# A change to a kernel

A Trainium2 kernel in raw Bass. Each change is traced through the code before it is run; then its result is given, and at the end why.

## The inputs

From the reference program:

~~~python
kernel_name = 'mk_perceiver_d2_seqx_r8_e2c65c'
~~~

The reference program's inputs, by name, type and shape:

~~~text
x: float32 [4, 128, 128]
ctx_1024: float32 [4, 2048, 128]
L0_xattn_Wq: float32 [128, 128]
L0_xattn_bq: float32 [128]
L0_xattn_Wk: float32 [128, 128]
L0_xattn_bk: float32 [128]
L0_xattn_Wv: float32 [128, 128]
L0_xattn_bv: float32 [128]
L0_xattn_Wo: float32 [128, 128]
L0_xattn_bo: float32 [128]
L0_attn_W_in: float32 [128, 512]
L0_attn_conv_w: float32 [256, 1, 4]
L0_attn_conv_b: float32 [256]
L0_attn_W_x: float32 [256, 40]
L0_attn_W_dt: float32 [8, 256]
L0_attn_b_dt: float32 [256]
L0_attn_A_log: float32 [256, 16]
L0_attn_D: float32 [256]
L0_attn_W_out: float32 [256, 128]
L0_ffn_w_gate: float32 [512, 128]
L0_ffn_w_up: float32 [512, 128]
L0_ffn_w_down: float32 [128, 512]
L1_xattn_Wg: float32 [128, 128]
L1_xattn_bg: float32 [128]
L1_xattn_Wo: float32 [128, 128]
L1_xattn_bo: float32 [128]
L1_attn_w_qkv: float32 [384, 128]
L1_attn_w_proj: float32 [128, 128]
L1_attn_b_proj: float32 [128]
L1_attn_rel_bias_table: float32 [32, 16]
L1_ffn_W1: float32 [512, 128]
L1_ffn_b1: float32 [512]
L1_ffn_W2: float32 [128, 512]
L1_ffn_b2: float32 [128]
~~~

## The kernel

This version passes the check below. Parts that the changes do not touch are left out, as marked.

~~~python
from contextlib import ExitStack
import concourse.bass as bass
from concourse import mybir
ALU = mybir.AluOpType
ACT = mybir.ActivationFunctionType
F32 = mybir.dt.float32
BF16 = mybir.dt.bfloat16
AX = mybir.AxisListType.X
P = 128
NB = 4
D = 128
T = NB * P
NH, HD = 16, 8
HG = 4
NG = NH // HG
KEYS = 2048
NC = KEYS // P
DH = 2
NS = 16
DTR = 8
CONV = 4
INNER = 512
IC = INNER // P
NDA = 4
NBUCKET = 32
# ... lines 26 to 28 left out
ROUND = 12582912.0
INV255 = 1.0 / 255.0
INV127 = 1.0 / 127.0
BC = 2 * NS
# ... lines 33 to 39 stand in the diff
ROWS = ["bo0", "bo1", "b_proj", "b2"]
LAG = 2
RING = 5
VALUES, SCALE, PROJECT, ADD, RSTD, NORM, TURN = 6, 7, 7, 8, 8, 9, 10
BY_HAND = 2
def due(t, stage):
    b = (t - stage) // NG
    return b if (t - stage) % NG == 0 and 0 <= b < NB else None
def in_loop(ph, t, stage):
    return due(t, stage) is not None and (ph == 0 or due(t, stage) < BY_HAND)
STEPS = NG * (NB - 1) + TURN + 1, 4 * NB
BY_PE = (4, 5, 7, 8, 9, 11, 12, 13, 15)
BY_B = tuple(n for n in range(NS) if n not in BY_PE)
C_GROUPS = [(0, 1), (1, 2), (2, 5), (5, 8), (8, 12), (12, NS)]
# ... lines 54 to 56 left out
FILLS = {"early_in": 24, "ctx_in": 3, "queries": 5, "bc_parts": 16, "loop": 12, "swiglu_in": 32, "gates": 7, "gates_rest": 4, "gated_in": 13}
SSM_GROUPS = [(0, 2, [(1, 0), (1, 2 * P)], (0, 0)), (2, 3, [(2, 0), (2, P)], (2, 2 * P)),
              (3, 4, [(3, 0), (5, 0)], (4, 0))]
def places(fields):
    at, out = 0, {}
    for name, width in fields:
        out[name] = (at, at + width)
        at += width
    return out, at
def two_layers(nc, early, cols, late, rows, ctx_T, taps, ctx, out):
    st = ExitStack()
    with st:
        def sb(name, shape, dt=F32):
            return st.enter_context(nc.sbuf_tensor(name, shape, dt))
# ... lines 71 to 73 left out
        co, n_cols = places(COLS)
        la, n_late = places(LATE)
        early_sb = sb("early_sb", [P, n_early])
        cols_sb = sb("cols_sb", [P, n_cols])
        late_sb = sb("late_sb", [P, n_late])
        rows_sb = sb("rows_sb", [P, len(ROWS), D])
        def E(name):
            return early_sb[:, ea[name][0]:ea[name][1]]
        def C(name, i=0, n=1):
            return cols_sb[:, co[name][0] + i:co[name][0] + i + n]
# ... lines 84 to 87 left out
        ident = E("ident")
        ctx_T_sb = sb("ctx_T_sb", [P, NB, NC, P])
        ctx_sb = sb("ctx_sb", [P, NB, NC, D])
        bias_vec = sb("bias_vec", [NH, 2 * P])
        REL = 2 * P - 1
        bias_dram = nc.dram_tensor("bias_scratch", (NH, P * (REL + 2)), F32)
        X = [E("x").rearrange("p (b d) -> p b d", b=NB)]
        X += [sb(f"x{i}", [P, NB, D])[:, :, :] for i in range(1, 7)]
        xb = sb("xb", [P, NB, D])
# ... lines 97 to 100 left out
        xn = sb("xn", [P, NB, D])
        xn_T = sb("xn_T", [P, T])
        ones = sb("ones", [P, P])
        eps_col = sb("eps_col", [P, 1])
# ... lines 105 to 111 stand in the diff
        diff = sb("diff", [P, 4, HG, P])
        ones_heads = sb("ones_heads", [P, HG, HG, HD])
        ln_sum = sb("ln_sum", [P, P])
# ... lines 115 to 117 left out
        used = {}
        def turn(branch, shape, dt=F32, at=None):
            size = 1
            for n in shape:
                size *= n
            words = size if dt == F32 else size // 2
            at = used.get(branch, 0) if at is None else at
            used[branch] = at + words
            assert used[branch] <= REGION, (branch, used[branch])
            flat = region[:, at:at + words]
            if dt != F32:
                flat = flat.bitcast(dt)
            if len(shape) == 1:
                return flat
# ... lines 132 to 138 stand in the diff
        delta = turn("ssm", [DH, T])
        du = turn("ssm", [DH, T])
        a_neg = sb("a_neg", [P, DH, NS])
        loop_at = used["ssm"]
        w_tap = turn("ssm", [CONV, DH * P])
        xn_pad = turn("ssm", [NB, CONV - 1 + P])
        used["ssm"] = loop_at + 4 * T
        sp = turn("ssm", [DH, 3, T])
        bc_rest = turn("ssm", [T])
        dt_low = turn("ssm", [T])
        bc_f32 = dt_low[0:BC, :]
        state = turn("ssm", [3, T], at=loop_at)
        read = turn("ssm", [3, T])
        skip = turn("skip", [DH, P], at=loop_at + 12 * T)
        y2 = turn("ssm", [DH, T])
        du_T = turn("ssm", [NB, DH, P])
        du_B = turn("ssm", [2, NB, DH, P])
        c_region = turn("ssm", [3, T])
        b_tok = sb("b_tok", [P, NB, NS])
        c_own = sb("c_own", [P, 2, T])
        c_dram = nc.dram_tensor("c_scratch", (NS, T), F32)
# ... lines 160 to 163 left out
        q_heads = turn("heads", [HG, T], at=8960)
        probs_T = turn("heads", [2 * NG, HG, P])
# ... lines 166 to 214 left out
        bank = [st.enter_context(nc.psum_tensor(f"bank{i}", [P, 512], F32)) for i in range(8)]
        def spread_bank(n):
            return BY_B.index(n) % 2 * 2
        def c_rows(n):
# ... lines 219 to 222 left out
            if n < 8:
                return (xn_T[:, :], k_T[:, :], xb[:, :, :].rearrange("p b d -> p (b d)"))[n - 5]
            if n < 12:
                return diff[:, n - 8].rearrange("p h k -> p (h k)")
# ... lines 227 to 230 left out
        def c_group(n):
            return next(i for i, (n0, n1) in enumerate(C_GROUPS) if n0 <= n < n1)
        def drives_before(k):
            return k - DH * sum(n < k // DH for n in BY_PE)
        def step_bank(w):
            return bank[w % (4 * NB) % RING]
        def late_proj(b):
            return bank[b - 1][:, 0:P]
        def turned_xn(n, b):
            if n == 2 and b >= 2:
                return bank[7][:, 3 * P:4 * P]
            at = bank[[7 - b % 2 * 4, 7, 5 + b % 2, 7 if b == 3 else b][n]]
            return at[:, b * P:b * P + P]
        def turned_hq(b):
            return bank[5 + b % 2][:, 0:256].bitcast(BF16)
        def down_at(b):
            return (bank[0][:, 0:D], bank[7][:, 0:D], bank[7][:, 3 * P:4 * P], bank[6][:, 3 * P:4 * P])[b]
        def queries_at(b):
# ... lines 249 to 261 stand in the diff
            hid hq hqT hqT_sb down g_ps g_sb g_scores c_gate_ps c_gate row_max shift p2 p2T p2T_sb mix mix_sb
            fin ext ext_ps ext_row rng z_inv z_out xnT_all xq8 hid_ps hid_sb h_round h_clip h_q h_q_last down8""".split()
        S = {n: sem("s_" + n) for n in names}
        ctx_T_in = [sem(f"s_ctx_T_in{b}") for b in range(NB)]
        ctx_T_rest_in = sem("s_ctx_T_rest_in")
        ctx_in = [sem(f"s_ctx_in{b}") for b in range(NB)]
        c_in = [sem(f"s_c_in{i}") for i in range(len(C_GROUPS))]
        def done(ins, name):
            return ins.then_inc(S[name], 1)
        block = st.enter_context(nc.Block())
# ... lines 272 to 282 stand in the diff
            sp_.dma_start(w_tap[:, :, :].rearrange("p j c -> p (j c)"), taps.partition_broadcast(P)).then_inc(S["taps_in"], 16)
            for b in range(NB):
                sp_.dma_start(ctx_sb[:, b, :, :], ctx[b].rearrange("(p r) d -> p r d", r=NC)).then_inc(ctx_in[b], 16)
            sp_.wait_ge(S["bc_f32"], 1)
            sp_.dma_start(c_dram.ap(), bc_f32[NS:BC, :]).then_inc(S["c_out"], 16)
            sp_.wait_ge(S["c_out"], 16)
            for n in range(NS):
                sp_.dma_start(c_rows(n), bass.AP(c_dram, n * T, [[0, P], [1, T]])).then_inc(c_in[c_group(n)], 16)
            sp_.wait_ge(S["bias_sb"], 1)
            sp_.wait_ge(S["state"], 2)
            skewed = bass.AP(bias_dram, 0, [[P * (REL + 2), NH], [REL + 2, P], [1, REL]])
            sp_.dma_start(skewed, bias_vec[:, None, 0:REL].to_broadcast([NH, P, REL])).then_inc(S["bias_out"], 16)
            sp_.wait_ge(S["bias_out"], 16)
            sp_.wait_ge(S["x_ready"], 3 * NB)
            by_query = bass.AP(bias_dram, P - 1, [[REL + 1, P], [P * (REL + 2), NH], [1, P]])
            sp_.dma_start(rel_bias[:, :, :], by_query).then_inc(S["bias_in"], 16)
            for b in (0, 2):
                sp_.wait_ge(S["x_ready"], 5 * NB + b + 1)
                sp_.dma_start(out[b], X[6][:, b, :]).then_inc(S["stored"], 16)
            sp_.wait_ge(S["stored"], 16 * NB)
        @block.gpsimd
        def _(pool):
            steps = [0]
            def link(ins):
                done(ins, "pool_step")
# ... lines 308 to 314 stand in the diff
            done(pool.memset(own, 1.0), "ones_heads")
# ... lines 316 to 324 stand in the diff
                if i:
                    pool.wait_ge(S["x_ready"], NB * i)
                else:
# ... lines 328 to 333 stand in the diff
            for j in range(CONV):
                done(pool.tensor_tensor(w_tap[:, j, :], L("w_in")[:, 0:DH * P], w_tap[:, j, :], ALU.mult), "w_tap")
            pool.wait_ge(S["w_scaled"], 1)
            def quantise_weight(i):
# ... lines 338 to 340 left out
                link(pool.tensor_scalar(w_tmp[:, :], L(w_names[i]), w_inv[:, i:i + 1], ROUND, ALU.mult, ALU.add))
                link(pool.tensor_scalar(w_tmp[:, :], w_tmp[:, :], ROUND + top_q, ROUND - top_q, ALU.min, ALU.max))
                done(pool.tensor_scalar(wq[i][:, :], w_tmp[:, :], -ROUND, 1.0, ALU.add, ALU.mult), "w_quant")
# ... lines 344 to 347 left out
            done(pool.tensor_tensor(delta[:, 1, :], du[:, 1, :], sp[:, 1, 1, :], ALU.add), "delta_rest")
            pool.wait_ge(S["delta_rest"], 1)
            pool.wait_ge(S["u"], DH * len(SSM_GROUPS))
            done(pool.tensor_tensor(du[:, 1, :], delta[:, 1, :], u[:, 1, :], ALU.mult), "du_rest")
            for k in range(NS * DH - 1):
# ... lines 353 to 357 left out
                done(pool.tensor_tensor(read[:, k % 3, :], state[:, k % 3, :], c_rows(n), ALU.mult), "read")
# ... lines 359 to 365 left out
            for b in (2, 3):
                pool.wait_ge(S["q_mul"], 2)
                link(pool.tensor_scalar(q_rnd[:, b, :], xn[:, b, :], q_mul[:, b:b + 1], ROUND, ALU.mult, ALU.add))
                done(pool.tensor_scalar(xq[:, b, :], q_rnd[:, b, :], -ROUND, None, ALU.add), "xq")
            for b in (2, 3):
                pool.wait_ge(S["h_mul"], 2)
                link(pool.tensor_scalar(h_rnd[:, b, :], hid[:, b, :], h_mul[:, b:b + 1], ROUND, ALU.mult, ALU.add))
                done(pool.tensor_scalar(hq[:, b, :], h_rnd[:, b, :], -ROUND, None, ALU.add), "hq")
            add_bias(3, "bo1")
            add_bias(4, "b_proj")
            for t in range(4 * NB):
                w = 16 + t
                pool.wait_ge(S["neg_max"], w + 1)
                pool.wait_ge(S["turned"], w - 3)
                done(pool.tensor_tensor(diff[:, w % 4], neg_biased[:, t % 3],
                                        neg_max[:, w % 4, :, None].to_broadcast([P, HG, P]), ALU.subtract), "diff")
            add_bias(5, "b2")
        @block.scalar
        def _(act):
            steps = [0]
            def link(ins):
                done(ins, "act_step")
                steps[0] += 1
                act.wait_ge(S["act_step"], steps[0])
            def rsqrt_var(i, b):
                act.wait_ge(S["ln_mv"], NB * i + b + 1)
                link(act.activation(lnv[:, b:b + 1], mv[:, b, 1:2], ACT.Ln, bias=eps_col[:, :]))
                done(act.activation(rstd[:, b:b + 1], lnv[:, b:b + 1], ACT.Exp, scale=-0.5), "ln_rstd")
            def copy_xn_T(n, b):
                act.wait_ge(S["xnT"], NB * n + b + 1)
                dst = xn_pad[:, b, CONV - 1:] if n == 1 else xn_T[:, b * P:b * P + P]
# ... lines 397 to 408 stand in the diff
                for hf in range(DH):
                    shared = conv_at[0][0] == conv_at[1][0]
                    act.wait_ge(S["conv_ps"], DH * i + (DH if shared else hf + 1))
                    at, col = conv_at[hf]
                    done(act.activation(u[:, hf, b0 * P:b1 * P], bank[at][:, col:col + n], ACT.Silu,
                                        bias=C("conv_b", hf)), "u")
            def gates(i):
                b0, b1, _, (gate_bank, at) = SSM_GROUPS[i]
                n = (b1 - b0) * P
                act.wait_ge(S["gates_ps"], i + 1)
                done(act.activation(gate[:, :, b0 * P:b1 * P],
                                    bank[gate_bank][:, at:at + DH * n].rearrange("p (h t) -> p h t", h=DH),
                                    ACT.Silu), "gate_sb")
            def exponentials(w):
                act.wait_ge(S["turned"], w + 1)
                if w // NG >= 2:
                    act.wait_ge(S["pv"], w // NG - 1)
                done(act.activation(probs_T[:, w % (2 * NG)].rearrange("p h q -> p (h q)"), step_bank(w)[:, :], ACT.Exp,
# ... lines 427 to 434 left out
            def self_keys(b):
                act.wait_ge(S["kv_ps"], 2 * NB + 1 + b // (NB - 1))
                done(act.activation(k_T[:, b * P:b * P + P], bank[6][:, b * P:b * P + P], ACT.Copy), "k_sb")
# ... lines 438 to 450 stand in the diff
                        rsqrt_var(1 if ph == 0 else 5, due(t, RSTD))
                        if ph == 0 and due(t, RSTD) == NB - 1:
                            act.preload_act_table_set("silu_and_others")
# ... lines 454 to 460 left out
            act.wait_ge(S["early_in"], 16)
            act.wait_ge(S["eps_set"], 1)
            rsqrt_var(0, 0)
            rsqrt_var(0, 1)
            copy_xn_T(0, 0)
            rsqrt_var(0, 2)
# ... lines 467 to 475 stand in the diff
            a_rates = a_neg[:, :, :].rearrange("p a n -> p (a n)")
            link(act.activation(a_rates, C("a_log", 0, DH * NS), ACT.Exp))
            done(act.activation(a_rates, a_rates, ACT.Copy, scale=-1.0), "a_neg")
# ... lines 479 to 486 left out
            for hf in range(DH):
                done(act.activation(skip[:, hf, :], ident, ACT.Copy, scale=C("d_skip", hf)), "skip")
            act.wait_ge(S["dbc_ps"], 1)
            done(act.activation(dt_low[96:96 + DTR, :], bank[6][96:96 + DTR, :], ACT.Copy), "dt_sb")
            act.wait_ge(S["bc_f32"], 1)
            done(act.activation(bc_parts[:, :], bank[6][0:3 * BC, :], ACT.Copy), "bc_hi")
            for hf in range(DH):
                act.wait_ge(S["dt_ps"], hf + 1)
                done(act.activation(sp[:, hf, 0, :], bank[4 + hf][:, :], ACT.Abs, bias=C("b_dt", hf)), "sp_abs")
            for hf in range(DH):
                act.wait_ge(S["sp_abs"], hf + 1)
                link(act.activation(sp[:, hf, 2, :], sp[:, hf, 0, :], ACT.Exp, scale=-1.0))
                done(act.activation(sp[:, hf, 1, :], sp[:, hf, 2, :], ACT.Ln, bias=1.0), "sp_exp")
            def copy_du_T(hf):
                act.wait_ge(S["duT"], hf + 1)
                done(act.activation(du_T[:, :, hf, :], bank[1][:, :].rearrange("p (b c) -> p b c", b=NB), ACT.Copy),
# ... lines 503 to 515 left out
            for k in range(NS * DH):
# ... lines 517 to 522 left out
                src = delta[:, hf, :].rearrange("p (b t) -> p b t", b=NB)[:, :, 1:]
# ... lines 524 to 608 left out
            for c in range(IC):
                act.wait_ge(S["hid_ps"], c + 1)
                done(act.activation(h_T[:, c, :], bank[c][:, :], ACT.Gelu, scale=zs[:, 0, 5:6],
                                    bias=C("b1", c)), "hid_sb")
            act.wait_ge(S["z_inv"], 2)
            for c in range(IC - 1):
                done(act.activation(h_r1[:, c, :], h_T[:, c, :], ACT.Identity, scale=zs[:, 1, 1:2], bias=round_col[:, :]),
                     "h_round")
            act.wait_ge(S["h_clip"], 1)
            done(act.activation(h_q[:, IC - 1, :], h_r2[:, IC - 1, :], ACT.Identity, bias=neg_round[:, :]), "h_q_last")
            for b in (1, 3):
                act.wait_ge(S["x_ready"], 5 * NB + b + 1)
                act.dma_start(out[b], X[6][:, b, :]).then_inc(S["stored"], 16)
        @block.vector
        def _(dve):
            steps = [0]
            def link(ins):
                done(ins, "dve_step")
                steps[0] += 1
                dve.wait_ge(S["dve_step"], steps[0])
            def mark(ins):
                done(ins, "dve_step")
                steps[0] += 1
                return steps[0]
            def after(step):
                dve.wait_ge(S["dve_step"], step)
            def moments(i, b):
                if i:
                    dve.wait_ge(S["x_ready"], NB * (i - 1) + b + 1)
                link(dve.bn_stats(stats[:, b, :], X[i][:, b, :]))
                done(dve.bn_aggr(mv[:, b, :], stats[:, b, :]), "ln_mv")
            def normed(i, b):
# ... lines 641 to 653 stand in the diff
                                       apply_absolute_value=True), "w_red")
            def weight_sums():
                dve.wait_ge(S["bias_vec"], 1)
                done(dve.tensor_copy(bias_vec[:, :], bank[6][0:NH, 2 * P:4 * P]), "bias_sb")
                link(dve.tensor_reduce(w_pair[:, :], bank[6][0:2, P:2 * P], AX, ALU.max))
                link(dve.tensor_scalar(w_scale[:, 0:3], bank[6][:, 0:3], 1.0 / (INNER * D), 1e-5, ALU.mult, ALU.max))
                done(dve.tensor_scalar(w_diag[:, :], ident[0:2, 0:2], w_pair[:, 0:1], None, ALU.mult), "w_diag")
            def weight_inverses():
                dve.wait_ge(S["w_all"], 1)
                link(dve.tensor_scalar(w_scale[:, 3:5], bank[6][:, 8:10], INV127, 1e-8, ALU.mult, ALU.max))
                done(dve.reciprocal(w_inv[:, :], w_scale[:, :]), "w_scaled")
            def queries(ph, b):
                dve.wait_ge(S["q_ps"], (2 if b else 1) if ph == 0 else 3 + b // (NB - 1))
                dve.wait_ge(S["cols_in"], 16)
                cols = slice(b * P, b * P + P)
                q = bank[5][:, None, cols].to_broadcast([P, HG, P])
                mask = C("head_mask", 0, HG)[:, :, None].to_broadcast([P, HG, P])
                if ph == 0:
                    ins = dve.scalar_tensor_tensor(q_heads[:, :, cols], q, C("bq"), mask, ALU.add, ALU.mult)
                else:
                    ins = dve.tensor_tensor(q_heads[:, :, cols], q, mask, ALU.mult)
                done(ins, "q_heads")
            def scaled(v):
# ... lines 677 to 679 left out
                done(dve.tensor_tensor(attn_T[:, v % 2, :], bank[5][:, 0:P], inv_sum[:, v % 2, :], ALU.mult), "attn")
            def maximum_of(w):
                dve.wait_ge(S["scores"], w + 1)
                done(dve.tensor_reduce(neg_max[:, w % 4, :], step_bank(w)[:, :].rearrange("p (h k) -> p h k", h=HG),
                                       AX, ALU.max, negate=True), "neg_max")
            def difference(w):
                dve.wait_ge(S["neg_max"], w + 1)
                if w >= 4:
                    dve.wait_ge(S["turned"], w - 3)
                done(dve.tensor_tensor(diff[:, w % 4], step_bank(w)[:, :].rearrange("p (h k) -> p h k", h=HG),
                                       neg_max[:, w % 4, :, None].to_broadcast([P, HG, P]), ALU.add), "diff")
            def biased(w):
                t, g = w - 16, w % NG
                src = step_bank(w)[:, :].rearrange("p (h k) -> p h k", h=HG)
                dve.wait_ge(S["scores"], w + 1)
                dve.wait_ge(S["bias_in"], 16)
                dve.wait_ge(S["diff"], w - 2)
# ... lines 697 to 705 left out
            def attention(ph):
                i_out = 1 if ph == 0 else 5
                for t in range(STEPS[ph]):
# ... lines 709 to 723 left out
                    if ph == 1 and t in (LAST_TURN + 2, LAST_TURN + 3):
                        dve.wait_ge(S["v_ps"], 1)
# ... lines 726 to 730 left out
                    if in_loop(ph, t, ADD):
# ... lines 732 to 734 left out
                        dve.wait_ge(S["xb_ready"], 1 if ph == 0 else 3)
# ... lines 736 to 759 left out
            def affine_bounds(i, w):
                z = zs[:, i, :]
                at = mark(dve.tensor_scalar(z[:, 7:8], rng[:, i, 1:2], z[:, 1:2], 255.0, ALU.mult, ALU.mult))
# ... lines 763 to 771 left out
            dve.wait_ge(S["early_in"], 16)
# ... lines 773 to 785 left out
            for rest, end in ((bank[6], 2 * BC), (bc_rest, BC)):
                link(dve.tensor_tensor(bc_rest[0:end, :], rest[0:end, :], bc_parts[0:end, :], ALU.subtract))
                done(dve.tensor_copy(bc_parts[0:end, :], bc_rest[0:end, :]), "bc_parts")
                dve.wait_ge(S["bc_parts"], 1 if end > BC else 2)
            for hf in range(DH):
                dve.wait_ge(S["sp_abs"], hf + 1)
                ins = dve.tensor_scalar(du[:, hf, :], bank[4 + hf][:, :], C("b_dt", hf), 0.0, ALU.add, ALU.max)
# ... lines 793 to 825 left out
            dve.wait_ge(c_in[c_group(NS - 1)], c_full(NS - 1))
# ... lines 827 to 830 left out
            for hf in range(DH):
                dve.wait_ge(S["y"], DH * (NS - 1) + hf + 1)
# ... lines 833 to 848 left out
            def token_steps(src, size, step, inv, mul, pair, ready, between=()):
                cols = slice(2 * pair, 2 * pair + 2)
                between = list(between) + [None] * 3
                at = mark(dve.tensor_reduce(size[:, cols], src[:, cols, :], AX, ALU.max, apply_absolute_value=True))
# ... lines 853 to 855 left out
                at = mark(dve.tensor_scalar(step[:, cols], size[:, cols], 1e-5, None, ALU.max))
# ... lines 857 to 859 left out
                at = mark(dve.reciprocal(inv[:, cols], step[:, cols]))
# ... lines 861 to 872 left out
            def gate_up_scales(pair):
                cols = slice(2 * pair, 2 * pair + 2)
# ... lines 875 to 888 left out
            def out_scale(pair):
                cols = slice(2 * pair, 2 * pair + 2)
# ... lines 891 to 921 left out
            def finish_gated(b):
# ... lines 923 to 926 left out
                dve.wait_ge(S["xb_ready"], 2)
                done(dve.scalar_tensor_tensor(X[4][:, b, :], bank[7][:, 128 + (b % 2) * P:256 + (b % 2) * P],
                                              inv[:, b:b + 1], xb[:, b, :], ALU.mult, ALU.add), "x_ready")
            def gate_columns(pair):
                cols = slice(2 * pair, 2 * pair + 2)
# ... lines 932 to 1015 left out
            def quantised(c):
                done(dve.tensor_scalar(h_q[:, c, :], h_r2[:, c, :], -ROUND, None, ALU.add), "h_q")
# ... lines 1018 to 1024 left out
            dve.wait_ge(S["xb_ready"], 4)
            dve.wait_ge(S["z_out"], 2)
            for b in range(NB):
                dve.wait_ge(S["down8"], b + 1)
                done(dve.scalar_tensor_tensor(X[6][:, b, :], bank[3 + b][:, 0:D], zs[:, 1, 5:6], xb[:, b, :],
                                              ALU.mult, ALU.add), "x_ready")
        @block.tensor
        def _(pe):
            def mm(dst, lhsT, rhs, start=True, stop=True):
                return pe.matmul(dst, lhsT, rhs, start=start, stop=stop)
            def turn_xn(i, n, b):
                pe.wait_ge(S["xn"], NB * i + b + 1)
                if n == 3:
                    pe.wait_ge(S["p2"] if b < 3 else S["x_ready"], 4 * NB)
                elif n == 1:
                    pe.wait_ge(S["xnT_sb"], NB + b)
# ... lines 1041 to 1067 stand in the diff
                pe.wait_ge(S["ones_set"], 1)
                pe.wait_ge(S["w_red"], 5)
                mm(bank[6][:, 0:3], ones[:, :], w_red[:, 0:3])
                pe.transpose(bank[6][0:2, P:2 * P], w_red[:, 3:5], ident)
                done(mm(bank[6][0:NH, 2 * P:4 * P], L("bias_table")[0:NBUCKET, :], L("bias_hot")[0:NBUCKET, :]), "bias_vec")
            def spread_maxima():
                pe.wait_ge(S["w_diag"], 1)
                done(mm(bank[6][:, 8:10], ones[0:2, :], w_diag[:, :]), "w_all")
            def channels(i, part):
                b0, b1, conv_at, (gate_bank, at) = SSM_GROUPS[i]
                n = (b1 - b0) * P
                pe.wait_ge(S["xnT_sb"], NB + b1)
                if part == "gates":
                    for hf in range(DH):
                        ins = mm(bank[gate_bank][:, at + hf * n:at + hf * n + n],
                                 L("w_in")[:, (DH + hf) * P:(DH + hf + 1) * P], xn_pad[:, b0:b1, CONV - 1:])
# ... lines 1084 to 1086 left out
                conv_bank, col = conv_at[part]
                for j in range(CONV):
                    ins = mm(bank[conv_bank][:, col:col + n], w_tap[:, j, part * P:part * P + P],
                             xn_pad[:, b0:b1, j:j + P], j == 0, j == CONV - 1)
                done(ins, "conv_ps")
            def self_queries_keys(b0, b1):
                cols = slice(b0 * P, b1 * P)
# ... lines 1094 to 1100 stand in the diff
                pe.wait_ge(S["xnT_sb"], 4 * NB)
                for b in range(NB):
                    ins = mm(bank[7][:, b * P:b * P + P], xn_T[:, b * P:b * P + P], L("wqkvT")[:, 2 * D:3 * D])
                done(ins, "v_ps")
            def turn_diff(w):
                pe.wait_ge(S["diff"], w + 1)
                for j in range(HG):
                    ins = pe.transpose(step_bank(w)[:, j * P:j * P + P], diff[:, w % 4, j, :], ident)
                done(ins, "turned")
            def heads(ph, b):
                v = ph * NB + b
                pe.wait_ge(S["probs_T_sb"], 4 * v + 4)
                pe.wait_ge(S["v_sb"], v + 1)
                pe.wait_ge(S["q_heads"], (ph + 1) * NB)
                pe.wait_ge(S["ones_heads"], 1)
                if b >= 1:
                    pe.wait_ge(S["attn"], v)
                for j in range(HG):
                    for g in range(NG):
                        mm(bank[5][32 * g:32 * g + 32, 0:P], v_heads[:, b, j, g].rearrange("p k d -> p (k d)"),
                           probs_T[:, (4 * v + g) % (2 * NG), j, :], j == 0, j == HG - 1)
                for j in range(HG):
                    for g in range(NG):
                        ins = mm(bank[5][32 * g:32 * g + 32, P:2 * P],
                                 ones_heads[:, j].rearrange("p k d -> p (k d)"),
                                 probs_T[:, (4 * v + g) % (2 * NG), j, :], j == 0, j == HG - 1)
                done(ins, "pv")
# ... lines 1128 to 1143 stand in the diff
                w_o = C("woT", 0, D) if ph == 0 else L("w_projT")
# ... lines 1145 to 1157 stand in the diff
                    if 0 <= t - LAG < 4 * NB:
# ... lines 1159 to 1168 stand in the diff
                        self_queries_keys(NB - 1, NB)
                    if ph == 1 and t == LAST_TURN + 1:
                        self_values()
                    if in_loop(ph, t, PROJECT):
                        v = ph * NB + due(t, PROJECT)
# ... lines 1174 to 1179 stand in the diff
                    if ph == 0:
                        for group, part in CHANNELS.get(t, ()):
                            channels(group, part)
                    if ph == 0 and t == WEIGHTS + 5:
                        weight_sums()
                    if ph == 0 and t == WEIGHTS + 6:
                        spread_maxima()
# ... lines 1187 to 1199 stand in the diff
                channels(2, part)
            for i, (b0, b1, _, _) in enumerate(SSM_GROUPS):
                cols = slice(b0 * P, b1 * P)
                for hf in range(DH):
# ... lines 1204 to 1206 left out
                    ins = mm(bank[6][0:DBC, cols], L("w_x")[:, hf * DBC:(hf + 1) * DBC], u[:, hf, cols],
# ... lines 1208 to 1210 left out
            for hf in range(DH):
                done(mm(bank[4 + hf][:, :], L("w_dt")[96:96 + DTR, hf * P:hf * P + P], dt_low[96:96 + DTR, :]), "dt_ps")
            keep_warm(FILLS["bc_parts"], 7)
            pe.wait_ge(S["bc_parts"], 2)
            pe.wait_ge(S["consts"], 2)
            def spread_b(n):
# ... lines 1217 to 1221 left out
                done(mm(bank[spread_bank(n)][:, :], one_hot_b[0:3 * BC, n:n + 1].to_broadcast([3 * BC, P]),
                        bc_parts[:, :]), "b_ps")
            def tokens_of_b():
                pe.wait_ge(S["bc_f32"], 1)
                for b in range(NB):
                    ins = pe.transpose(bank[1][:, b * BC:b * BC + BC], bc_f32[:, b * P:b * P + P], ident[0:BC, 0:BC])
# ... lines 1228 to 1405 left out
            def late_project(b):
                v = NB + b
                pe.wait_ge(S["xb_ready"], 3)
                pe.wait_ge(S["neg_max"], 8 * NB)
# ... lines 1410 to 1431 left out
            pe.wait_ge(S["consts"], 3)
# ... lines 1433 to 1439 left out
            for i, c in enumerate((0, 1, IC - 1, 2)):
# ... lines 1441 to 1444 left out
                for b in range(NB):
                    ins = mm(bank[3 + b][:, 0:D], h_q[:, c, b * P:b * P + P], wq[4][:, c * P:c * P + P],
                             i == 0, i == IC - 1)
                    if i == IC - 1:
                        done(ins, "down8")
def buckets():
    import math
    import numpy as np
    half, exact, far = NBUCKET // 2, NBUCKET // 4, 128
    rel = np.arange(2 * P) - (P - 1)
    dist = np.abs(rel)
    large = exact + (np.log(np.maximum(dist, 1).astype(np.float32) / np.float32(exact)) / np.float32(math.log(far / exact))
                     * np.float32(half - exact)).astype(np.int32)
    b = (rel > 0) * half + np.where(dist < exact, dist, np.minimum(large, half - 1))
    hot = np.zeros((P, 2 * P), np.float32)
    hot[b, np.arange(2 * P)] = 1.0
    return hot
def packed(inputs):
    import numpy as np
    a = {k: np.asarray(v) for k, v in inputs.items()}
    def rows_of(m, at=0):
        out = np.zeros((P, m.shape[1]), np.float32)
        out[at:at + m.shape[0]] = m
# ... lines 1468 to 1470 left out
    def col(v):
        return v.reshape(-1, P).T
    head_mask = np.zeros((P, HG), np.float32)
    one_hot = np.zeros((P, BC), np.float32)
    for p in range(P):
        head_mask[p, p // HD % HG] = HD ** -0.5
        if p < 3 * BC:
            one_hot[p, p % BC] = 1.0
    head_rows = np.zeros((P, D), np.float32)
    for h in range(NH):
        head_rows[h, h * HD:(h + 1) * HD] = 1.0
    w_x = a["L0_attn_W_x"]
    w_x = np.concatenate([w_x[:, DTR:]] * 3 + [w_x[:, :DTR]], 1)
    early = {"x": a["x"].transpose(1, 0, 2).reshape(P, T), "ident": np.eye(P, dtype=np.float32),
             "wqT": a["L0_xattn_Wq"].T, "wkT": a["L0_xattn_Wk"].T, "wvT": a["L0_xattn_Wv"].T}
    cols = {"bq": col(a["L0_xattn_bq"]), "bk": col(a["L0_xattn_bk"]), "bv": col(a["L0_xattn_bv"]), "head_mask": head_mask,
            "conv_b": col(a["L0_attn_conv_b"]),
            "b_dt": col(a["L0_attn_b_dt"]), "d_skip": col(a["L0_attn_D"]), "a_log": by_chunk(a["L0_attn_A_log"]),
            "b1": col(a["L1_ffn_b1"]), "bg": col(a["L1_xattn_bg"]), "one_hot": one_hot,
            "woT": a["L0_xattn_Wo"].T, "head_rows": head_rows}
    late = {"w_in": a["L0_attn_W_in"], "w_x": by_chunk(w_x), "w_dt": rows_of(a["L0_attn_W_dt"], 96),
# ... lines 1492 to 1495 left out
    rows = [a[n] for n in ("L0_xattn_bo", "L1_xattn_bo", "L1_attn_b_proj", "L1_ffn_b2")]
    context = a["ctx_1024"]
    return {
        "early": np.ascontiguousarray(np.concatenate([early[n] for n, _ in EARLY], 1)),
        "cols": np.ascontiguousarray(np.concatenate([cols[n] for n, _ in COLS], 1)),
        "late": np.ascontiguousarray(np.concatenate([late[n] for n, _ in LATE], 1)),
        "rows": np.ascontiguousarray(np.concatenate(rows)),
        "ctx_T": np.ascontiguousarray(context.reshape(NB, P, NG, HG, D).transpose(0, 4, 3, 2, 1).reshape(NB, D, NC, P)),
        "taps": np.ascontiguousarray(a["L0_attn_conv_w"].reshape(DH * P, CONV).T.reshape(-1)),
        "ctx": np.ascontiguousarray(context),
    }
def kernel(**inputs):
# ... lines 1508 to 1512 left out
    out = nc.dram_tensor("out", (NB, P, D), F32, kind="ExternalOutput").ap()
# ... lines 1514 to 1516 left out
~~~

## The check

Each version is built for the chip and then run in the instruction-level simulator with its race detector on. The run must end, and the outputs must be finite and agree with the reference within bounds. A version can fail by a data race, a semaphore race, a deadlock, NaN or inf, wrong values, a read of memory that it has not written, or a refusal by the build. The simulator fills memory that was never written with NaN and refuses most reads of bytes that still belong to an earlier tile.

## Change 1, to the kernel above

~~~diff
--- before.py
+++ after.py
@@ -33,7 +33,7 @@
 DBC = 3 * BC + DTR
 EARLY = [("x", T), ("ident", P), ("wqT", D), ("wkT", D), ("wvT", D)]
 COLS = [("bq", 1), ("bk", 1), ("bv", 1), ("head_mask", HG), ("conv_b", DH), ("b_dt", DH), ("d_skip", DH),
-        ("a_log", DH * NS), ("b1", IC), ("bg", 1), ("one_hot", BC), ("woT", D), ("head_rows", D)]
+        ("a_log", DH * NS), ("b1", IC), ("bg", 1), ("one_hot", BC), ("woT", D)]
 LATE = [("w_in", 4 * P), ("w_x", DH * DBC), ("w_dt", DH * P), ("w_out", DH * D), ("w_gateT", INNER),
         ("w_upT", INNER), ("w_downT", INNER), ("w1T", INNER), ("w2T", INNER), ("wgT", D), ("wo1", D),
         ("wqkvT", 3 * D), ("w_projT", D), ("bias_table", NH), ("bias_hot", 2 * P)]
@@ -105,7 +105,9 @@
         round_col = sb("round_col", [P, 1])
         ident_b = sb("ident_b", [P, P], BF16)
         one_hot_b = sb("one_hot_b", [P, BC], BF16)
-        v_T = sb("v_T", [P, P])
+        own_half = sb("own_half", [P, 2])
+        k_bias = sb("k_bias", [P, 2])
+        v_bias = sb("v_bias", [P, P])
         k_T = sb("k_T", [P, T])
         v_heads = sb("v_heads", [P, NB, HG, NG, HG, HD])
         neg_max = sb("neg_max", [P, 4, HG])
@@ -132,7 +134,7 @@
             names = "abcdef"[:len(shape)]
             return flat.rearrange(f"p ({' '.join(names)}) -> p {' '.join(names)}", **dict(zip(names, shape)))
         decay = turn("ssm", [NDA, T])
-        wz = turn("heads", [2, HG, NG, HG, HD], at=used["ssm"])
+        wz = turn("heads", [HG, NG, HG, HD], at=used["ssm"])
         u = turn("ssm", [DH, T])
         gate = turn("ssm", [DH, T])
         bc_parts = sb("bc_parts", [3 * BC, T], BF16)
@@ -249,13 +251,18 @@
             return (bank[7][:, P:2 * P], bank[4][:, P:2 * P], bank[7][:, P:2 * P], bank[7][:, 2 * P:3 * P])[b]
         def turned_xq(b):
             return bank[0 if b % 2 else 7][:, 0:P // 2].bitcast(BF16)
-        def kv_bank(v, i):
-            return bank[4 if v == 0 and i == 1 else 6]
-        def v_tok_at(v):
-            return bank[6 if v else 4][:, 2 * P:3 * P]
-        names = """taps_in early_in cols_in late_in rows_in bias_out bias_in stored consts ones_set eps_set act_step dve_step
+        def kv_bank(v, r):
+            return bank[4 if v == 0 and r == 1 else 6]
+        def v_tok_at(v, r):
+            return bank[6 if v else 4][:, (2 + r) * P:(3 + r) * P]
+        def kv_T(v, r):
+            at = v % 2 * 2 * P + r * P
+            return k_T[:, at:at + P]
+        def v_slot(j):
+            return (j + HG // 2) % HG
+        names = """taps_in early_in cols_in cols_rest_in k_bias v_bias_ps v_bias late_in rows_in bias_out bias_in stored consts ones_set eps_set act_step dve_step
             pool_step w_red w_diag w_all w_scaled w_quant bias_vec bias_sb ln_mv ln_rstd xn xnT xnT_sb x_ready
-            xb_ready q_ps q_heads wz kv_ps k_sb vT_sb v_tok_ps v_ps v_sb scores neg_max diff turned ones_heads
+            xb_ready q_ps q_heads wz kv_ps k_sb v_tok_ps v_ps v_sb scores neg_max diff turned ones_heads
             probs_T_sb pv ln_sum inv_sum attn proj gates_ps conv_ps w_tap u gate_sb dbc_ps
             bc_hi bc_parts dt_sb dt_ps sp_abs sp_exp dt_base delta delta_rest du du_rest read_last skip a_neg pads b_ps bc_f32 c_out
             decay drive drive_pe b_tok_ps b_tok duT duT_sb du_B state read y y2 out_ps q_mul q_rnd h_mul h_rnd xq q_gate xqT xqT_sb gate_ps up_ps silu
@@ -272,11 +279,14 @@
         @block.sync
         def _(sp_):
             sp_.dma_start(early_sb[:, :], early).then_inc(S["early_in"], 16)
-            for half, here in ((slice(0, NC // 2), ctx_T_in[0]), (slice(NC // 2, NC), ctx_T_rest_in)):
-                sp_.dma_start(ctx_T_sb[:, 0, half, :], ctx_T[0][:, half, :]).then_inc(here, 16)
-            sp_.dma_start(cols_sb[:, :], cols).then_inc(S["cols_in"], 16)
+            small = co["woT"][0]
+            sp_.dma_start(ctx_T_sb[:, 0, 0:NC // 2, :], ctx_T[0][:, 0:NC // 2, :]).then_inc(ctx_T_in[0], 16)
+            sp_.dma_start(cols_sb[:, 0:small], cols[:, 0:small]).then_inc(S["cols_in"], 16)
+            sp_.dma_start(ctx_T_sb[:, 0, NC // 2:NC, :], ctx_T[0][:, NC // 2:NC, :]).then_inc(ctx_T_rest_in, 16)
             for b in range(1, NB):
                 sp_.dma_start(ctx_T_sb[:, b, :, :], ctx_T[b]).then_inc(ctx_T_in[b], 16)
+                if b == 1:
+                    sp_.dma_start(cols_sb[:, small:], cols[:, small:]).then_inc(S["cols_rest_in"], 16)
             sp_.dma_start(rows_sb[:, :, :].rearrange("p r d -> p (r d)"),
                           rows.partition_broadcast(P)).then_inc(S["rows_in"], 16)
             sp_.dma_start(late_sb[:, :], late).then_inc(S["late_in"], 16)
@@ -308,7 +318,7 @@
                 steps[0] += 1
                 pool.wait_ge(S["pool_step"], steps[0])
             done(pool.memset(ones[:, :], 1.0), "ones_set")
-            link(pool.memset(wz[:, :, :, :, :, :].rearrange("p i j g k d -> p (i j g k d)"), 0.0))
+            link(pool.memset(wz[:, :, :, :, :].rearrange("p j g k d -> p (j g k d)"), 0.0))
             done(pool.memset(v_heads[:, :, :, :, :, :].rearrange("p b j g k d -> p (b j g k d)"), 0.0), "pads")
             link(pool.memset(ones_heads[:, :, :, :].rearrange("p j k d -> p (j k d)"), 0.0))
             own = bass.AP(ones_heads, 0, [[HG * HG * HD, P], [(HG + 1) * HD, HG], [1, HD]])
@@ -316,9 +326,9 @@
             done(pool.memset(xn_pad[:, :, 0:CONV - 1], 0.0), "pads")
             done(pool.memset(decay[:, :, 0:T:P], 0.0), "pads")
             pool.wait_ge(S["early_in"], 16)
-            for i, name in enumerate(("wkT", "wvT")):
-                for j in range(HG):
-                    done(pool.tensor_copy(wz[:, i, j, :, j, :],
+            for j in range(HG):
+                for name, slot in (("wkT", j), ("wvT", v_slot(j))):
+                    done(pool.tensor_copy(wz[:, j, :, slot, :],
                                           E(name).rearrange("p (g k d) -> p g k d", g=NG, k=HG)[:, :, j, :]), "wz")
             def add_bias(i, name):
                 pool.wait_ge(S["rows_in"], 16)
@@ -328,6 +338,10 @@
                     pool.wait_ge(S["early_in"], 16)
                 done(pool.tensor_tensor(xb[:, :, :], X[i], row(name)[:, None, :].to_broadcast([P, NB, D]), ALU.add),
                      "xb_ready")
+            pool.wait_ge(S["cols_in"], 16)
+            masks = C("head_mask", 0, HG).rearrange("p (r k) -> p r k", r=2)
+            link(pool.tensor_tensor(own_half[:, :], masks[:, :, 0], masks[:, :, 1], ALU.add))
+            done(pool.tensor_scalar(k_bias[:, :], own_half[:, :], 0.0, C("bk"), ALU.is_gt, ALU.mult), "k_bias")
             add_bias(0, "bo0")
             pool.wait_ge(S["late_in"], 16)
             pool.wait_ge(S["taps_in"], 16)
@@ -397,12 +411,11 @@
                 if n == 1:
                     act.wait_ge(S["pads"], 2)
                 done(act.activation(dst, turned_xn(n, b), ACT.Copy), "xnT_sb")
-            def keys(v):
-                act.wait_ge(S["kv_ps"], 2 * v + 2 if v else 1)
-                done(act.activation(k_T[:, v * P:v * P + P], bank[6][:, 0:P], ACT.Identity, bias=C("bk")), "k_sb")
-            def values(v):
-                act.wait_ge(S["kv_ps"], 2 * v + 2)
-                done(act.activation(v_T[:, :], kv_bank(v, 1)[:, P:2 * P], ACT.Identity, bias=C("bv")), "vT_sb")
+            def keys_values(v):
+                for r in range(2):
+                    act.wait_ge(S["kv_ps"], 2 * v + 2 if v else r + 1)
+                    done(act.activation(kv_T(v, r), kv_bank(v, r)[:, r * P:r * P + P], ACT.Identity,
+                                        bias=k_bias[:, r:r + 1]), "k_sb")
             def channel_inputs(i):
                 b0, b1, conv_at, _ = SSM_GROUPS[i]
                 n = (b1 - b0) * P
@@ -438,13 +451,9 @@
             def attention(ph):
                 for t in range(STEPS[ph]):
                     if ph == 0 and t % NG == 3 and t // NG + 1 < NB:
-                        keys(t // NG + 1)
+                        keys_values(t // NG + 1)
                     if 0 <= t - LAG < 4 * NB:
                         exponentials(ph * 16 + t - LAG)
-                    if ph == 0 and t == 1:
-                        values(0)
-                    if ph == 0 and t % NG == 3 and t // NG + 1 < NB:
-                        values(t // NG + 1)
                     if due(t, VALUES) is not None:
                         inverse(ph * NB + due(t, VALUES))
                     if in_loop(ph, t, RSTD):
@@ -467,9 +476,12 @@
             copy_xn_T(0, 1)
             rsqrt_var(0, 3)
             act.wait_ge(S["cols_in"], 16)
-            keys(0)
+            act.wait_ge(S["k_bias"], 1)
+            keys_values(0)
             copy_xn_T(0, 2)
             copy_xn_T(0, 3)
+            act.wait_ge(S["v_bias_ps"], 1)
+            done(act.activation(v_bias[:, :], kv_bank(0, 1)[:, 0:P], ACT.Copy), "v_bias")
             done(act.activation(one_hot_b[:, :], C("one_hot", 0, BC), ACT.Copy), "consts")
             done(act.activation(ident_b[:, :], ident, ACT.Copy), "consts")
             done(act.activation(ident_255[:, :], ident[0:2 * IC, 0:2 * IC], ACT.Copy, scale=INV255), "consts")
@@ -641,13 +653,21 @@
                 dve.wait_ge(S["ln_rstd"], NB * i + b + 1)
                 done(dve.tensor_scalar(xn[:, b, :], X[i][:, b, :], mv[:, b, 0:1], rstd[:, b:b + 1],
                                        ALU.subtract, ALU.mult), "xn")
+            def own_values(b, j0, n):
+                return bass.AP(v_heads, b * HG * NG * HG * HD + j0 * (NG * HG + 1) * HD,
+                               [[NB * HG * NG * HG * HD, P], [(NG * HG + 1) * HD, n], [HG * HD, NG], [1, HD]])
             def place_values(b, src):
-                own = bass.AP(v_heads, b * HG * NG * HG * HD,
-                              [[NB * HG * NG * HG * HD, P], [(NG * HG + 1) * HD, HG], [HG * HD, NG], [1, HD]])
-                return dve.tensor_copy(own, src.rearrange("p (g j d) -> p j g d", g=NG, j=HG))
+                return dve.tensor_copy(own_values(b, 0, HG), src.rearrange("p (g j d) -> p j g d", g=NG, j=HG))
             def keys_values(v):
                 dve.wait_ge(S["v_tok_ps"], v + 1)
-                done(place_values(v, v_tok_at(v)), "v_sb")
+                dve.wait_ge(S["v_bias"], 1)
+                half = HG // 2
+                for r in range(2):
+                    turned = v_tok_at(v, r).rearrange("p (g k d) -> p k g d", g=NG, k=HG)
+                    slot = v_slot(half * r)
+                    bias = v_bias[:, :].rearrange("p (g k d) -> p k g d", g=NG, k=HG)[:, half * r:half * r + half]
+                    ins = dve.tensor_tensor(own_values(v, half * r, half), turned[:, slot:slot + half], bias, ALU.add)
+                done(ins, "v_sb")
             def reduce_weight(i):
                 dve.wait_ge(S["late_in"], 16)
                 done(dve.tensor_reduce(w_red[:, i:i + 1], L(w_names[i]), AX, ALU.add if i < 3 else ALU.max,
@@ -1041,27 +1061,33 @@
                 elif b >= 2:
                     pe.wait_ge(S["xnT_sb"], NB * n + b - 1)
                 if n == 0 and b == 0:
-                    pe.wait_ge(S["wz"], HG)
+                    pe.wait_ge(S["wz"], 1)
                 done(pe.transpose(turned_xn(n, b), xn[:, b, :], ident), "xnT")
             def keep_warm(n, at):
                 for _ in range(n):
                     mm(bank[at][:, 0:2 * P], ones[:, :].bitcast(BF16)[:, 0:P], ones[:, :].bitcast(BF16))
-            def keys_values(v, i):
+            def keys_values(v):
                 if v >= 2:
                     pe.wait_ge(S["v_sb"], v)
                 elif v == 1:
                     pe.wait_ge(S["k_sb"], 1)
                 for j in range(HG):
-                    pe.wait_ge(ctx_T_rest_in if v == 0 and j >= HG // 2 else ctx_T_in[v], 16)
+                    r, first = j // (HG // 2), j % (HG // 2) == 0
+                    if v == 0:
+                        pe.wait_ge(S["wz"], 2 * (j + 1))
+                    pe.wait_ge(ctx_T_rest_in if v == 0 and r else ctx_T_in[v], 16)
                     for g in range(NG):
-                        ins = mm(kv_bank(v, i)[32 * g:32 * g + 32, i * P:i * P + P],
-                                 wz[:, i, j, g].rearrange("p k d -> p (k d)"),
-                                 ctx_T_sb[:, v, NG * j + g, :], j == 0, j == HG - 1)
-                done(ins, "kv_ps")
+                        ins = mm(kv_bank(v, r)[32 * g:32 * g + 32, r * P:r * P + P], wz[:, j, g].rearrange("p k d -> p (k d)"),
+                                 ctx_T_sb[:, v, NG * j + g, :], first, not first)
+                    if not first:
+                        done(ins, "kv_ps")
             def turn_values(v):
-                pe.wait_ge(S["k_sb"], v + 1)
-                pe.wait_ge(S["vT_sb"], v + 1)
-                done(pe.transpose(v_tok_at(v), v_T[:, :], ident), "v_tok_ps")
+                pe.wait_ge(S["k_sb"], 2 * v + 2)
+                if v == 0:
+                    pe.wait_ge(S["v_bias"], 1)
+                for r in range(2):
+                    ins = pe.transpose(v_tok_at(v, r), kv_T(v, r), ident)
+                done(ins, "v_tok_ps")
             def weight_sums():
                 pe.wait_ge(S["v_sb"], NB)
                 pe.wait_ge(S["late_in"], 16)
@@ -1094,7 +1120,7 @@
                 pe.wait_ge(S["xnT_sb"], 3 * NB + b1)
                 if b0:
                     pe.wait_ge(S["q_heads"], NB + b0)
-                    pe.wait_ge(S["k_sb"], NB + b0)
+                    pe.wait_ge(S["k_sb"], 2 * NB + b0)
                 done(mm(bank[5][:, cols], L("wqkvT")[:, 0:D], xn_T[:, cols]), "q_ps")
                 done(mm(bank[6][:, cols], L("wqkvT")[:, D:2 * D], xn_T[:, cols]), "kv_ps")
             def self_values():
@@ -1128,16 +1154,17 @@
             def scores(ph, t):
                 b, g0 = t // NG, t % NG
                 cols = slice(b * P, b * P + P)
-                pe.wait_ge(S["k_sb"], ph * NB + b + 1)
+                pe.wait_ge(S["k_sb"], 2 * NB + b + 1 if ph else 2 * b + 2)
                 pe.wait_ge(S["q_heads"], ph * NB + b + 1)
                 if t >= RING - 1:
                     pe.wait_ge(S["probs_T_sb"], ph * 16 + t + 2 - RING)
                 if ph == 0 and t == RING - 1:
                     pe.wait_ge(S["v_sb"], 1)
                 for j in range(HG):
+                    keys = k_T[:, cols] if ph else kv_T(b, j // (HG // 2))
                     for i in range(2):
                         rows = slice(32 * (g0 + i), 32 * (g0 + i) + 32)
-                        ins = mm(step_bank(t + i)[:, j * P:j * P + P], q_heads[rows, j, cols], k_T[rows, cols])
+                        ins = mm(step_bank(t + i)[:, j * P:j * P + P], q_heads[rows, j, cols], keys[rows, :])
                         if j == HG - 1:
                             done(ins, "scores")
             def attention(ph):
@@ -1145,13 +1172,13 @@
                 for t in range(STEPS[ph]):
                     if t < 4 * NB and t % 2 == 0:
                         scores(ph, t)
-                    if ph == 0 and t % NG == 0 and 0 < t // NG < NB:
-                        turn_values(t // NG)
                     if ph == 0 and t == 0:
                         turn_xn(0, 0, 2)
                         turn_xn(0, 0, 3)
-                        pe.wait_ge(S["wz"], 2 * HG)
-                        keys_values(0, 1)
+                        pe.wait_ge(S["k_sb"], 2)
+                        done(mm(kv_bank(0, 1)[:, 0:P], C("bv").to_broadcast([P, P]), ident), "v_bias_ps")
+                    if ph == 0 and t % NG == 0 and t // NG < NB:
+                        turn_values(t // NG)
                     if ph == 0 and t == 1:
                         pe.wait_ge(S["xnT_sb"], NB)
                         done(mm(bank[5][:, P:T], E("wqT"), xn_T[:, P:T]), "q_ps")
@@ -1159,10 +1186,8 @@
                         turn_diff(ph * 16 + t - LAG)
                     if due(t, VALUES) is not None:
                         heads(ph, due(t, VALUES))
-                    if ph == 0 and t % NG in (1, 2) and t // NG + 1 < NB:
-                        keys_values(t // NG + 1, t % NG - 1)
-                    if ph == 0 and t == 2:
-                        turn_values(0)
+                    if ph == 0 and t % NG == 1 and t // NG + 1 < NB:
+                        keys_values(t // NG + 1)
                     if ph == 1 and t == LAST_TURN:
                         turn_xn(4, 3, NB - 1)
                     if ph == 1 and t == LAST_QK:
@@ -1174,6 +1199,8 @@
                         pe.wait_ge(S["attn"], v + 1)
                         if due(t, PROJECT):
                             pe.wait_ge(S["x_ready"], (0 if ph == 0 else 4 * NB) + due(t, PROJECT))
+                        if v == 0:
+                            pe.wait_ge(S["cols_rest_in"], 16)
                         done(mm(bank[5][:, 2 * P:3 * P], attn_T[:, v % 2, :], w_o), "proj")
                     if ph == 0 and due(t, TURN) is not None:
                         turn_xn(1, 1, due(t, TURN))
@@ -1187,13 +1214,12 @@
             pe.wait_ge(S["ones_set"], 1)
             keep_warm(FILLS["early_in"], 7)
             pe.wait_ge(S["early_in"], 16)
-            pe.wait_ge(S["wz"], HG)
             turn_xn(0, 0, 0)
             turn_xn(0, 0, 1)
             pe.wait_ge(S["xnT_sb"], 1)
             done(mm(bank[5][:, 0:P], E("wqT"), xn_T[:, 0:P]), "q_ps")
             keep_warm(FILLS["ctx_in"], 7)
-            keys_values(0, 0)
+            keys_values(0)
             keep_warm(FILLS["queries"], 7)
             attention(0)
             for part in (0, 1, "gates"):
~~~

### Trace

1. Hunks in order.
- `COLS` loses `head_rows`, so `woT` is its last field.
- `v_T` goes; `own_half`, `k_bias` and `v_bias` come.
- `wz` halves to `[HG, NG, HG, HD]`.
- Semaphores `cols_rest_in`, `k_bias`, `v_bias_ps` and `v_bias` come; `vT_sb` goes.
- SP splits the `cols` load at `small`.
- Pool fills `wz` with K and V in different slots and computes `k_bias`.
- ACT: `keys_values(v)` does two copies per v, and a `v_bias` copy is added.
- DVE: `keys_values` uses two `tensor_tensor` adds.
- PE: `keys_values(v)` runs once per v, `turn_values` transposes twice, `scores` picks `kv_T`, the `v_bias_ps` matmul is added, and `k_sb` counts change.

2. Is the packed projection right? For head j of group g, `wz[:, j, g]` holds Wk in slot j and Wv in slot `(j + 2) % 4`. Half r=0 sums j=0,1: K in slots 0,1 and V in 2,3. Half r=1: K in 2,3 and V in 0,1. Within a half the four slots are disjoint, and the memset zeros add nothing. `first, not first` gives start at j=0,2 and stop at j=1,3. Each g writes its own quadrant, so interleaved starts across g do not clear one another; the Trainium skill's PSUM page gives the zero region as the bank times the quadrants written. For v≥1 the r=1 start in bank 6 clears bits of the finished r=0 group but not its data.

3. K bias. `masks[:, :, 0] + masks[:, :, 1]` is positive only for partitions whose `p // 8 % 4` lies in half r. `is_gt 0.0` then `mult C("bk")` gives bk on K rows and 0 on V rows. Shapes are [P,2] on both sides, all in SBUF, on Pool, with one immediate and one pointer scalar. The result is right. Pool waits `cols_in` and links the add; ACT waits `k_bias` 1.

4. Scores. `q_heads[rows, j]` is masked to head slot j, and `kv_T(b, j // 2)` carries K for slot j. V rows meet a zero multiplier and are finite. The products match the old ones.

5. V bias. `C("bv").to_broadcast([P, P])` as lhsT with `ident` gives out[m, n] = bv[n], laid out (g k d). DVE for r=0 takes slots 2,3 and bias k 0,1 into j 0,1; for r=1 it takes slots 0,1 and bias k 2,3 into j 2,3. `own_values` offset `j0 * (NG*HG+1) * HD` = j0·136 matches the old step. All operands are [P,2,4,8], one input in PSUM and one in SBUF, which is legal.

6. Counts. `kv_ps` rises 2 per v, 8 in all, and `self_keys` still waits `2 * NB + 1 + ...`. ACT's `k_sb` rises 2 per v: `scores` waits 2, 4, 6, 8 in phase 0 and 9 to 12 in phase 1, while self keys give 9 to 12. `self_queries_keys` for b0=3 waits 11, that is three self copies. `wz` is waited at 2, 4, 6, 8 and receives 8.

7. Could t=0 deadlock? PE: `keys_values(0)`, `scores(0,0)` on `k_sb` 2, `turn_xn` 2 and 3, the bias matmul, then `turn_values(0)` on `v_bias` 1. ACT: `rsqrt_var(0, 3)` is issued before `keys_values(0)`, then copies 2 and 3 (fed by those `turn_xn`), then `v_bias_ps`, then `v_bias`. Every wait is met by something issued earlier in the other queue. `turn_xn` 3 needs `xnT_sb` 2, given by `copy_xn_T(0, 1)` before the keys.

8. Bank 4. PE writes [P:2P] (r=1, v=0); ACT reads it, giving `k_sb` 2; PE waits 2 and writes [0:P]; ACT reads it, giving `v_bias` 1; PE waits that, then transposes to [2P:4P]. DVE reads after `v_tok_ps` 1. The next PE write is `scores(0,4)`, which waits `v_sb` 1. Nothing overlaps.

9. Bank 6. v=0, r=0: ACT's read is covered by `k_sb` 2 before t=1. At t=1 PE writes v=1 in [0:2P]. ACT at t=3 waits `kv_ps` 4 before either read, so it never reads while half 1 is written. At t=4 `turn_values(1)` waits `k_sb` 4, then writes [2P:4P]. At t=5 `keys_values(2)` waits `v_sb` 2. v=3 is at t=9 and waits `v_sb` 3; its turn at t=12 waits `k_sb` 8. Then `weight_sums` waits `v_sb` 4.

10. `k_T` has two slots. ACT overwrites v=0's slot with v=2 after `kv_ps` 6. PE issued `scores` t=0,2 and `turn_values(0)` before those matmuls at t=5, and the skill's TensorE page states that matmuls complete in program order. v=3 over v=1: readers at t=4,6, new `kv_ps` at t=9. Self keys come after phase 0 readers by the same chain.

11. Removed waits. `pe.wait_ge(S["wz"], HG)` and the one on `2 * HG` are replaced by per-j waits, which reach 8 before any `v_tok_ps`. `vT_sb` is replaced by `k_sb` 2v+2, since both halves live in `kv_T`. `wz` now has its last reader at t=9 rather than 10, so later owners of that region are no worse off.

12. `v_sb` is attached only to DVE's second add. Could the first still be in flight when PE reads `v_heads` or rewrites the bank? VectorE's queue is strict FIFO, and the vector page says the next op starts only after the previous pipe drains unless it is not held. Both adds start at quadrant 0 with equal sources and are not held, so their starts may be closer; their write streams still pass one in-order pipe. Some doubt stays on how the race detector counts this, as no printed line pairs two DVE ops that way.

13. `cols`. `small` = 1+1+1+4+2+2+2+32+4+1+32 = 82 columns. Everything but `woT` is inside. PE waits `cols_rest_in` at v=0 before the only printed read of `woT`. `C("bv")` on PE is covered through `k_sb` 2, since ACT waited `cols_in`. SBUF shrinks: 1024 bytes leave per partition, 528 come, and no tile nears a new limit.

14. Hidden lines might name `v_T`, `vT_sb` or `head_rows`; no printed line does. The DVE call of `keys_values` is left out, but its inputs now arrive no later in PE order.

15. Weighing. No certain fault was found. The riskiest new access is the pair of DVE adds behind a single `v_sb`, closed by VectorE's in-order queue; next comes bank 4's three tenants, closed by `pe.wait_ge(S["v_bias"], 1)` and the `v_sb` 1 wait in `scores`. The forecast is that the version passes; a data race at the pair of adds is the leading alternative.

Verdict before the run: it passes the check (chance of passing: 80 in 100).

### Result

The version passed the check. It also gave the right result on a Trainium2 chip.

## Why change 1 passed

A near version failed with a data race:

~~~text
PsumBankConflict: PSUM bank conflict (core 0): Activation READ(bank6) and the earlier PE WRITE(bank6) both use PSUM bank 6, partitions 0-31, and nothing orders them: the earlier instruction is PE instruction #43 and engine Activation is only synchronized with PE instructions through #38.
Prior Instruction I-1913 :  PE Matmult wait:S[s_ctx_T_rest_in]>=16 out=[dt.float32@bank6_set+128:[[512, 32], [1, 128]]] in=[dt.float32@ctx_T_sb_set+1536:[[8192, 128], [1, 128]], dt.float32@region_set+2432:[[15104, 128], [1, 32]]] start_tensor_calc=False stop_tensor_calc=True tile_size=(128, 32) tile_position=(0, 0) 
[cut]
~~~

From that version to this one (the hunks that bear on the fault; 11 others are left out):

~~~diff
--- before.py
+++ after.py
@@ -249,4 +252,8 @@
         def turned_xq(b):
             return bank[0 if b % 2 else 7][:, 0:P // 2].bitcast(BF16)
+        def kv_bank(v, r):
+            return bank[4 if v == 0 and r == 1 else 6]
+        def v_tok_at(v, r):
+            return bank[6 if v else 4][:, (2 + r) * P:(3 + r) * P]
         def kv_T(v, r):
             at = v % 2 * 2 * P + r * P
@@ -400,6 +414,7 @@
             def keys_values(v):
                 for r in range(2):
-                    act.wait_ge(S["kv_ps"], 2 * v + r + 1)
-                    done(act.activation(kv_T(v, r), bank[6][:, r * P:r * P + P], ACT.Identity, bias=C("b_kv", r)), "k_sb")
+                    act.wait_ge(S["kv_ps"], 2 * v + 2 if v else r + 1)
+                    done(act.activation(kv_T(v, r), kv_bank(v, r)[:, r * P:r * P + P], ACT.Identity,
+                                        bias=k_bias[:, r:r + 1]), "k_sb")
             def channel_inputs(i):
                 b0, b1, conv_at, _ = SSM_GROUPS[i]
@@ -1048,6 +1068,8 @@
                     mm(bank[at][:, 0:2 * P], ones[:, :].bitcast(BF16)[:, 0:P], ones[:, :].bitcast(BF16))
             def keys_values(v):
-                if v:
-                    pe.wait_ge(S["k_sb"], 2 * v)
+                if v >= 2:
+                    pe.wait_ge(S["v_sb"], v)
+                elif v == 1:
+                    pe.wait_ge(S["k_sb"], 1)
                 for j in range(HG):
                     r, first = j // (HG // 2), j % (HG // 2) == 0
@@ -1056,5 +1078,5 @@
                     pe.wait_ge(ctx_T_rest_in if v == 0 and r else ctx_T_in[v], 16)
                     for g in range(NG):
-                        ins = mm(bank[6][32 * g:32 * g + 32, r * P:r * P + P], wz[:, j, g].rearrange("p k d -> p (k d)"),
+                        ins = mm(kv_bank(v, r)[32 * g:32 * g + 32, r * P:r * P + P], wz[:, j, g].rearrange("p k d -> p (k d)"),
                                  ctx_T_sb[:, v, NG * j + g, :], first, not first)
                     if not first:
@@ -1062,8 +1084,8 @@
             def turn_values(v):
                 pe.wait_ge(S["k_sb"], 2 * v + 2)
-                if v:
-                    pe.wait_ge(S["v_sb"], v)
+                if v == 0:
+                    pe.wait_ge(S["v_bias"], 1)
                 for r in range(2):
-                    ins = pe.transpose(bank[6][:, (2 + r) * P:(3 + r) * P], kv_T(v, r), ident)
+                    ins = pe.transpose(v_tok_at(v, r), kv_T(v, r), ident)
                 done(ins, "v_tok_ps")
             def weight_sums():
@@ -1137,4 +1159,6 @@
                 if t >= RING - 1:
                     pe.wait_ge(S["probs_T_sb"], ph * 16 + t + 2 - RING)
+                if ph == 0 and t == RING - 1:
+                    pe.wait_ge(S["v_sb"], 1)
                 for j in range(HG):
                     keys = k_T[:, cols] if ph else kv_T(b, j // (HG // 2))
~~~

The weakest place is ACT reading one half of the projection while PE still writes the other. For v=0 ACT waits only `r + 1`, so its r=0 read may start after `kv_ps` 1, while PE goes on with j=2 and 3. `kv_bank(v, r)` puts that second half in bank 4, so the read of bank 6 meets no write. For v≥1 both halves share bank 6, and `2 * v + 2 if v else r + 1` delays both reads until both halves are done.

The near version kept both halves in bank 6 with `2 * v + r + 1`. The PE instruction named has `ctx_T_sb_set+1536`, that is 12·128: j=3, g=0, v=0, waiting `s_ctx_T_rest_in`. Counting back, #38 is likely j=1, g=3, the one that raised `kv_ps` to 1; #43 is five later. The columns differ, yet the message reports the pair by bank and partitions. The PSUM page gives the same rule: different engines are kept apart by bank and quadrant, not by address.

DVE's reads of turned values are kept apart likewise: v=0's are in bank 4, released to `scores` by `v_sb` 1, and from v=2 PE waits `pe.wait_ge(S["v_sb"], v)` before writing bank 6.

The trace in hindsight. The forecast was right. Step 9 decided most of it: ACT waits `kv_ps` 4 before reading either half of v=1, and PE waits `v_sb` 2 before v=2. Steps 8 and 9 place v=0's halves in banks 4 and 6, but never state the pair that the near run reports, v=0's r=0 read during its r=1 write; step 15 ranks another place as riskiest. Step 14 is false in one part: printed lines of `packed` still name `head_rows`, as in `head_rows = np.zeros((P, D), np.float32)` and `"head_rows": head_rows`. They do no harm, because the concatenation takes only the names in `COLS`. Recounted: 82 small columns, 1024 bytes out against 528 in, `k_sb` 9 to 12 and the wait for 11. The pass settles step 12's doubt for the race detector, and the correct chip result shows no harm in that run. The rest of step 14 rested on left-out lines.

To carry over. When a PSUM result is split into halves signalled separately, check that the engine reading the first half is in another bank or quadrant than the matmuls of the second, or waits for both, or that PE waits for that read before it writes the second; disjoint columns of one bank and quadrant do not help.
